# Rebalancing attention softmax-sum and max-tile work between the Vector and Pool engines, and reordering the expert GELU passes on the Scalar engine

A Trainium2 kernel in raw Bass, reviewed for correctness before it was run.

## The reference

~~~python
import numpy as np
import jax
import jax.numpy as jnp
def _softmax(x, axis=-1):
    return jax.nn.softmax(x, axis=axis)
def _gelu(x):
    return jax.nn.gelu(x, approximate=True)
def _silu(x):
    return jax.nn.silu(x)
def _sigmoid(x):
    return jax.nn.sigmoid(x)
def _layernorm(x, axis=-1, eps=1e-05):
    m = jnp.mean(x, axis=axis, keepdims=True)
    v = jnp.var(x, axis=axis, keepdims=True)
    return (x - m) / jnp.sqrt(v + eps)
def _scatter_add(tgt, idx, src, axis=0):
    return tgt.at[idx].add(src)
def _segment_sum(src, seg, n):
    return jax.ops.segment_sum(src, seg, n)
kernel_name = 'mk_recurrent_d1_jaxref_r8_4167d1'
def setup_inputs(seed: int=0):
    np.random.seed(seed)
    _w = jnp.asarray
    def _L0_attn_setup():
        import jax, jax.numpy as jnp
        import numpy as np
        L, H, D, DH, DF = (4, 16, 128, 64, 512)
        B, S = (4, 128)
        def layer_norm(x, g, b):
            mu = jnp.mean(x, axis=-1, keepdims=True)
            var = jnp.mean((x - mu) ** 2, axis=-1, keepdims=True)
            return (x - mu) * jax.lax.rsqrt(var + 1e-05) * g + b
        def pos_encoding(seq_len, d):
            pos = jnp.arange(seq_len - 1, -1, -1, dtype=jnp.float32)
            freq = 1.0 / 10000.0 ** (jnp.arange(0, d, 2, dtype=jnp.float32) / d)
            ang = pos[:, None] * freq[None, :]
            return jnp.concatenate([jnp.sin(ang), jnp.cos(ang)], axis=-1)
        key = jax.random.key(seed)
        ks = jax.random.split(key, 16)
        s = 0.02
        return {'x': jax.random.normal(ks[0], (B, S, D), jnp.float32), 'W_qkv': jax.random.normal(ks[1], (L, D, 3 * H * DH), jnp.float32) * s, 'W_r': jax.random.normal(ks[2], (L, D, H * DH), jnp.float32) * s, 'W_o': jax.random.normal(ks[3], (L, H * DH, D), jnp.float32) * s, 'u': jax.random.normal(ks[4], (H, DH), jnp.float32) * s, 'v': jax.random.normal(ks[5], (H, DH), jnp.float32) * s, 'ln1_g': jnp.ones((L, D), jnp.float32), 'ln1_b': jnp.zeros((L, D), jnp.float32), 'W_ff1': jax.random.normal(ks[6], (L, D, DF), jnp.float32) * s, 'b_ff1': jnp.zeros((L, DF), jnp.float32), 'W_ff2': jax.random.normal(ks[7], (L, DF, D), jnp.float32) * s, 'b_ff2': jnp.zeros((L, D), jnp.float32), 'ln2_g': jnp.ones((L, D), jnp.float32), 'ln2_b': jnp.zeros((L, D), jnp.float32)}
    _L0_attn_in = _L0_attn_setup()
    def _L0_ffn_setup():
        import jax, jax.numpy as jnp
        import numpy as np
        K = 2
        key = jax.random.key(seed)
        ks = jax.random.split(key, 6)
        B, S, D, U, E = (2, 256, 128, 512, 8)
        return {'x': jax.random.normal(ks[0], (B, S, D), dtype=jnp.float32), 'w_router': jax.random.normal(ks[1], (E, D), dtype=jnp.float32), 'w_up': jax.random.normal(ks[2], (E, U, D), dtype=jnp.float32), 'b_up': jax.random.normal(ks[3], (E, U), dtype=jnp.float32), 'w_down': jax.random.normal(ks[4], (E, D, U), dtype=jnp.float32), 'b_down': jax.random.normal(ks[5], (E, D), dtype=jnp.float32)}
    _L0_ffn_in = _L0_ffn_setup()
    _d = {'L0_attn_x': _L0_attn_in['x'], 'L0_attn_W_qkv': _L0_attn_in['W_qkv'], 'L0_attn_W_r': _L0_attn_in['W_r'], 'L0_attn_W_o': _L0_attn_in['W_o'], 'L0_attn_u': _L0_attn_in['u'], 'L0_attn_v': _L0_attn_in['v'], 'L0_attn_ln1_g': _L0_attn_in['ln1_g'], 'L0_attn_ln1_b': _L0_attn_in['ln1_b'], 'L0_attn_W_ff1': _L0_attn_in['W_ff1'], 'L0_attn_b_ff1': _L0_attn_in['b_ff1'], 'L0_attn_W_ff2': _L0_attn_in['W_ff2'], 'L0_attn_b_ff2': _L0_attn_in['b_ff2'], 'L0_attn_ln2_g': _L0_attn_in['ln2_g'], 'L0_attn_ln2_b': _L0_attn_in['ln2_b'], 'L0_ffn_w_router': _L0_ffn_in['w_router'], 'L0_ffn_w_up': _L0_ffn_in['w_up'], 'L0_ffn_b_up': _L0_ffn_in['b_up'], 'L0_ffn_w_down': _L0_ffn_in['w_down'], 'L0_ffn_b_down': _L0_ffn_in['b_down']}
    _x0 = _d['L0_attn_x']
    _d['L0_attn_x'] = jax.random.normal(jax.random.fold_in(jax.random.key(seed), 1), (2, 1024, 128), dtype=_x0.dtype)
    del _x0
    return _d
def reference(L0_attn_x, L0_attn_W_qkv, L0_attn_W_r, L0_attn_W_o, L0_attn_u, L0_attn_v, L0_attn_ln1_g, L0_attn_ln1_b, L0_attn_W_ff1, L0_attn_b_ff1, L0_attn_W_ff2, L0_attn_b_ff2, L0_attn_ln2_g, L0_attn_ln2_b, L0_ffn_w_router, L0_ffn_w_up, L0_ffn_b_up, L0_ffn_w_down, L0_ffn_b_down):
    def _L0_attn_ref(x, W_qkv, W_r, W_o, u, v, ln1_g, ln1_b, W_ff1, b_ff1, W_ff2, b_ff2, ln2_g, ln2_b):
        import jax, jax.numpy as jnp
        import numpy as np
        L, H, D, DH, DF = (4, 16, 128, 64, 512)
        B, S = (4, 128)
        def layer_norm(x, g, b):
            mu = jnp.mean(x, axis=-1, keepdims=True)
            var = jnp.mean((x - mu) ** 2, axis=-1, keepdims=True)
            return (x - mu) * jax.lax.rsqrt(var + 1e-05) * g + b
        def pos_encoding(seq_len, d):
            pos = jnp.arange(seq_len - 1, -1, -1, dtype=jnp.float32)
            freq = 1.0 / 10000.0 ** (jnp.arange(0, d, 2, dtype=jnp.float32) / d)
            ang = pos[:, None] * freq[None, :]
            return jnp.concatenate([jnp.sin(ang), jnp.cos(ang)], axis=-1)
        b, s_len, _ = x.shape
        r = pos_encoding(s_len, D)
        h = x
        inv_sqrt_d = 1.0 / jnp.sqrt(jnp.float32(DH))
        for i in range(L):
            qkv = h @ W_qkv[i]
            q, k, val = jnp.split(qkv, 3, axis=-1)
            q = q.reshape(b, s_len, H, DH)
            k = k.reshape(b, s_len, H, DH)
            val = val.reshape(b, s_len, H, DH)
            kr = (r @ W_r[i]).reshape(s_len, H, DH)
            AC = jnp.einsum('bqhd,bkhd->bhqk', q + u, k)
            BD = jnp.einsum('bqhd,khd->bhqk', q + v, kr)
            prob = jax.nn.softmax((AC + BD) * inv_sqrt_d, axis=-1)
            vec = jnp.einsum('bhqk,bkhd->bqhd', prob, val).reshape(b, s_len, H * DH)
            h = layer_norm(h + vec @ W_o[i], ln1_g[i], ln1_b[i])
            ff = jax.nn.relu(h @ W_ff1[i] + b_ff1[i]) @ W_ff2[i] + b_ff2[i]
            h = layer_norm(ff, ln2_g[i], ln2_b[i])
        return h
    def _L0_ffn_ref(x, w_router, w_up, b_up, w_down, b_down):
        import jax, jax.numpy as jnp
        import numpy as np
        K = 2
        logits = jnp.einsum('bsd,ed->bse', x, w_router)
        top_logits, idx = jax.lax.top_k(logits, K)
        router_weights = jax.nn.softmax(top_logits, axis=-1)
        h = jnp.einsum('eud,bsd->bseu', w_up, x) + b_up[None, None]
        h = jax.nn.gelu(h, approximate=False)
        y = jnp.einsum('edu,bseu->bsed', w_down, h) + b_down[None, None]
        y_k = jnp.take_along_axis(y, idx[..., None], axis=2)
        out = jnp.einsum('bskd,bsk->bsd', y_k, router_weights)
        return out
    x = L0_attn_x
    xn = _layernorm(x, axis=-1)
    s = _L0_attn_ref(xn, L0_attn_W_qkv, L0_attn_W_r, L0_attn_W_o, L0_attn_u, L0_attn_v, L0_attn_ln1_g, L0_attn_ln1_b, L0_attn_W_ff1, L0_attn_b_ff1, L0_attn_W_ff2, L0_attn_b_ff2, L0_attn_ln2_g, L0_attn_ln2_b)
    g = _silu(_L0_ffn_ref(xn, L0_ffn_w_router, L0_ffn_w_up, L0_ffn_b_up, L0_ffn_w_down, L0_ffn_b_down))
    x = x + s * g
    return x
_drawn_inputs = setup_inputs
def setup_inputs(seed=0):
    import zlib
    import numpy as np
    out = dict(_drawn_inputs(seed))
    spreads = {'L0_attn_ln1_g': (1.0, 0.2),
     'L0_attn_ln1_b': (0.0, 0.1),
     'L0_attn_b_ff1': (0.0, 0.1),
     'L0_attn_b_ff2': (0.0, 0.1),
     'L0_attn_ln2_g': (1.0, 0.2),
     'L0_attn_ln2_b': (0.0, 0.1)}
    factors = {'L0_attn_W_r': 177.495, 'L0_attn_u': 200.0, 'L0_attn_v': 188.149, 'L0_ffn_b_down': 8.0}
    for name, (base, spread) in spreads.items():
        noise = np.random.default_rng([zlib.crc32(name.encode()), seed]).standard_normal(out[name].shape)
        drawn = base * np.exp(spread * noise) if base else spread * noise
        out[name] = jnp.asarray(drawn.astype(out[name].dtype))
    for name, factor in factors.items():
        out[name] = (out[name] * factor).astype(out[name].dtype)
    return out
~~~

## The kernel before

This version passed the check below.

Parts that the change does not touch are left out, as marked.

~~~python
from contextlib import ExitStack
import concourse.bass as bass
from concourse import mybir
LAYERS, BATCH, SEQ, D, HEADS, DH, FF = 4, 2, 1024, 128, 16, 64, 512
EXPERTS, UP = 8, 512
PAIRS = HEADS // 2
KT = SEQ // 128
HALF = 512
TOK = BATCH * SEQ
MX_TILES = 32
PROJ = [("k", 0), ("k", 1), ("q", 0), ("q", 1)]
PROJ_AT = {6: 0, 8: 1, 11: 2, 13: 3}
MX_AT = ["", "", "", "bc", "abc", "ab", "abc", "ab", "abc", "ab", "abc", "ab", "abc", "ab", "abc", "ab"]
FIRST_MX_AT = ["abc", "abc", "ab", "", "", "abc", "abc", "abc", "abc", "abc", "abc", "abc", "abc", "abc", "abc", "ab"]
BEFORE = 24
POOL_BOTH = (4, 6, 10, 12, 14)
DONE = 8 * (HEADS - 2)
RC_AT = 7
SPLIT_AT = 4
EXP0 = 64
TAIL_AT = 1
SUM_AT = 9
def build(nc, a, out_t):
    f32 = mybir.dt.float32
    f32r = mybir.dt.float32r
    ALU = mybir.AluOpType
    ACT = mybir.ActivationFunctionType
    AX = mybir.AxisListType.X
    SCALE = DH ** -0.5
    EPS = 1e-5
    ctx = ExitStack()
    with ctx:
        def sb(name, shape, dt=f32):
            return ctx.enter_context(nc.sbuf_tensor(name, shape, dt))
        def sem(name):
            return ctx.enter_context(nc.semaphore(name))
        xn_dram = nc.dram_tensor("xn_scratch", [BATCH + 1, D, SEQ], f32).ap()
        g_dram = nc.dram_tensor("gate_scratch", [BATCH, D, SEQ], f32).ap()
        route_dram = nc.dram_tensor("route_scratch", [EXPERTS, TOK], f32).ap()
        v_dram = nc.dram_tensor("v_scratch", [KT, 128, HEADS * DH], f32).ap()
        c_dram = nc.dram_tensor("c_scratch", [HEADS, 2, SEQ], f32).ap()
        rowsum_dram = nc.dram_tensor("rowsum_scratch", [PAIRS, 2, SEQ], f32).ap()
        ident = sb("ident", [128, 128])
        r_hi = sb("r_hi", [D, SEQ], f32r)
        r_lo = sb("r_lo", [D, SEQ], f32r)
        sel = sb("sel", [2 * HEADS, PAIRS, 128], f32r)
        ones = sb("ones", [128, 64])
        zeros = sb("zeros", [128, HALF])
        hT = sb("hT", [D, SEQ])
        h_hi = sb("h_hi", [D, SEQ], f32r)
        h_lo = sb("h_lo", [D, SEQ], f32r)
        big = sb("big", [128, 8 * SEQ])
        probs = sb("probs", [128, 4, HALF])
        acc = sb("acc", [128, 2, 2, HALF])
        w_o = sb("w_o", [128, PAIRS, D])
        w_f1 = sb("w_f1", [D, FF])
        w_f2 = sb("w_f2", [128, 4, D])
        par = sb("par", [D, 9])
        q1 = sb("q1", [128, 2, 2, SEQ], f32r)
        q2 = sb("q2", [128, 2, 2, SEQ], f32r)
        k1 = sb("k1", [128, 2, 2, SEQ], f32r)
        k2 = sb("k2", [128, 2, 2, SEQ], f32r)
        qm = sb("qm", [128, 2, SEQ], f32r)
        kq_hi = sb("kq_hi", [128, 2, SEQ], f32r)
        kq_lo = sb("kq_lo", [128, 2, SEQ], f32r)
        v_slot = sb("v_slot", [128, 2, KT, 128])
        w_raw = sb("w_raw", [D, 3, 128])
        w_hi = sb("w_hi", [D, 3, 128], f32r)
        w_lo = sb("w_lo", [D, 3, 128], f32r)
        mx = sb("mx", [128, 2, 2, 4, 2])
        mx_all = sb("mx_all", [128, 2, 2, 4])
        m_hl = sb("m_hl", [128, 2, 2, 2, 4], f32r)
        srow = sb("srow", [128, SEQ])
        rc = sb("rc", [128, 128])
        rcp = sb("rcp", [128, 128])
        rc_hi = sb("rc_hi", [128, 128], f32r)
        rc_lo = sb("rc_lo", [128, 128], f32r)
        rrow = sb("rrow", [2 * HEADS, SEQ], f32r)
        rrow_last = sb("rrow_last", [4, SEQ], f32r)
        sel_last = sb("sel_last", [4, 128], f32r)
        bst = sb("bst", [128, 4, 6])
        mv = sb("mv", [128, 4, 2])
        var4 = sb("var4", [128, 4])
        rs_l = sb("rs_l", [128, 4])
        rs_y = sb("rs_y", [128, 4])
        rs_t = sb("rs_t", [128, 3, 4])
        rstd = sb("rstd", [128, 4])
        c_hl = sb("c_hl", [HEADS, 2, SEQ], f32r)
        wku = sb("wku", [D, HEADS])
        wrv = sb("wrv", [D, HEADS])
        bias_e = sb("bias_e", [128, 2, 5])
        lg = sb("lg", [128, 16, EXPERTS])
        w_rt = sb("w_rt", [D, EXPERTS])
        rt3 = sb("rt3", [128, 16])
        vecT = big[:, :].rearrange("p (a n) -> p a n", a=PAIRS)
        st_wv, st_rT, st_out, st_x, st_wk, st_wr, st_u, st_v = (big[:, SEQ * i:SEQ * (i + 1)] for i in range(8))
        wv_hi, wv_lo = k1[:, 1, 0, :], k1[:, 1, 1, :]
        c_first = [t[:, i, :].bitcast(f32) for t in (kq_hi, kq_lo) for i in range(2)]
        st_val = (st_wk, st_wr, st_u, st_v)
        hid = big[:, 0:4 * SEQ].rearrange("p (f n) -> p f n", f=4)
        flat_acc = acc[:, :, :, :].rearrange("p a b n -> p (a b n)")
        flat_probs = probs[:, :, :].rearrange("p a n -> p (a n)")
        xT = flat_acc[:, 0:SEQ]
        yT = flat_probs[:, 0:SEQ].rearrange("p (t n) -> p t n", n=128)
        xn = big[:, 0:TOK]
        gacc = big[:, TOK:2 * TOK]
        gate_b = [big[:, TOK * (2 + i):TOK * (3 + i)] for i in range(2)]
        e_up = [w_f1[:, :], w_f2[:, :, :].rearrange("p a n -> p (a n)")]
        e_dn = [w_o[:, 0:4, :], w_o[:, 4:8, :]]
        e_h = [probs, acc[:, :, :, :].rearrange("p a b n -> p (a b) n")]
        flat = lambda x: x[:, :, :, :].rearrange("p a b n -> p (a b n)")
        xn_hi, xn_lo = flat(k2)[:, 0:TOK], flat(k2)[:, TOK:2 * TOK]
        e_w = [[flat(q2)[:, (2 * i + j) * SEQ:(2 * i + j + 1) * SEQ] for j in range(2)] for i in range(2)]
        e_hid = [[flat(x)[:, i * TOK:(i + 1) * TOK].rearrange("p (f n) -> p f n", f=4) for x in (q1, k1)] for i in range(2)]
        e_tmp = v_slot[:, 0, 0:4, :].rearrange("p a n -> p (a n)")
        rt1, rt2 = (srow[:, 128 * i:128 * (i + 1)].rearrange("p (t e) -> p t e", t=16) for i in range(2))
        tie = srow[:, 256:256 + EXPERTS * EXPERTS].rearrange("p (e j) -> p e j", e=EXPERTS)
        route_t = v_slot[0:EXPERTS, :, :, :].rearrange("p a b n -> p (a b n)")
        cmp_a = gate_b[0][:, 0:1024].rearrange("p (t e j) -> p t e j", t=16, e=EXPERTS)
        cmp_b = gate_b[0][:, 1024:2048].rearrange("p (t e j) -> p t e j", t=16, e=EXPERTS)
        sel_last_raw = gate_b[1][0:4, 1024:1152]
        sel_raw = gate_b[1][0:2 * HEADS, 0:1024]
        bank = [ctx.enter_context(nc.psum_tensor(f"bank{i}", [128, HALF], f32)) for i in range(4)]
        mxp = ctx.enter_context(nc.psum_tensor("mxp", [128, 2, HALF], f32))
        pv = ctx.enter_context(nc.psum_tensor("pv", [128, HALF], f32))
        pj = ctx.enter_context(nc.psum_tensor("pj", [128, HALF], f32))
        acc_bank = [pv, pj]
        first_bank = [pj, pv, bank[2], bank[3]]
        consts = sem("consts_loaded")
        ready0 = sem("constants_ready")
        seeded = sem("semaphores_seeded")
        x_in = sem("x_loaded")
        ln_t, ln_var, ln_rs, ln_y, ln_b, ln_out = (sem(s) for s in (
            "ln_transposed", "ln_variance", "ln_rstd", "ln_normalised", "ln_back", "ln_out"))
        dve_chain, act_chain = sem("dve_chain"), sem("act_chain")
        xn_out = sem("xn_stored")
        lg_done, route_ln, route_ex, route_g, route_tr, route_cp, route_out = (sem(s) for s in (
            "logits", "route_sub", "route_exp", "route_gates", "route_transposed", "route_copied", "route_stored"))
        e_in = [sem("expert_weights0"), sem("expert_weights1")]
        gate_in = [sem("expert_gate0"), sem("expert_gate1")]
        wv_chain, wv_split = sem("wv_hi_done"), sem("wv_split")
        ones_in = sem("ones_rows_loaded")
        xn_chain, xn_split = sem("xn_hi_done"), sem("xn_split")
        ew_chain, ew_split = sem("expert_hi_done"), sem("expert_split")
        ghi_done, glo_done = sem("gelu_hi_done"), sem("gelu_lo_done")
        up_done, gelu_done, down_done, mo_acc = (sem(s) for s in ("up_done", "gelu_done", "down_done", "expert_added"))
        sig, gfin, g_out = sem("sigmoid_done"), sem("gate_final"), sem("gate_stored")
        h_in = sem("h_loaded")
# ... lines 149 to 168 left out
        SEEDS = [(exp_done, EXP0 + 4), (pv_done, 2), (add_done[0], 2), (add_done[1], 2), (sum_cp, 1), (pv_ev, 1),
                 (sum_mm, 3), (sum_out, 1), (k2_rows, 1), (qm_rows, 1), (score_tiles, 1), (mx_mm, 1), (mx_red, 2),
                 (st_done, 1), (op_done, 1), (f2_mm, 1),
                 (proj, 1), (w_split, 1), (m_row[0], 1), (m_row[1], 1),
                 (mo_acc, 8), (gelu_done, 4), (down_done, 2), (fin_done, 2), (res_out, 16)]
        block = ctx.enter_context(nc.Block())
        @block.sync
        def _(sp):
# ... lines 177 to 191 left out
            def expert_weights(s, e):
                sp.dma_start(e_up[s], a["w_upT"][e]).then_inc(e_in[s], 16)
                sp.dma_start(e_dn[s], a["w_downT"][e].rearrange("(c p) d -> p c d", p=128)).then_inc(e_in[s], 16)
                sp.dma_start(bias_e[:, s, :], a["bias_e"][e]).then_inc(e_in[s], 16)
            def load_c_weights(l, wk, u, wr, v):
                sp.dma_start(wk, a["W_k"][l]).then_inc(cw_in, 16)
# ... lines 198 to 365 left out
        def _(pe):
# ... lines 367 to 392 left out
            for t in range(16):
                last = nc.tensor.transpose(bank[t // 4][0:EXPERTS, (t % 4) * 128:(t % 4 + 1) * 128], lg[:, t, :], ident[:, :])
                if t % 4 == 3:
                    last.then_inc(route_tr, 1)
            pe.wait_ge(route_cp, 4)
            pe.wait_ge(xn_split, 1)
            with pe.Fori(0, EXPERTS // 2) as ep:
                for s in range(2):
                    e = ep * 2 + s
                    def up(tc):
                        ts = slice(tc * HALF, (tc + 1) * HALF)
                        for f in range(4):
                            pe.wait_ge(gelu_done, (e * 4 + tc) * 4 + f + 1)
                            fs = slice(f * 128, (f + 1) * 128)
                            nc.tensor.matmul(bank[f][:, :], e_w[s][0][:, fs], xn_hi[:, ts], start=True, stop=False)
                            nc.tensor.matmul(bank[f][:, :], e_w[s][0][:, fs], xn_lo[:, ts], start=False, stop=False)
                            nc.tensor.matmul(bank[f][:, :], e_w[s][1][:, fs], xn_hi[:, ts], start=False, stop=True)\
                                .then_inc(up_done, 1)
                    def down(tc):
                        pe.wait_ge(mo_acc, e * 4 + tc + 7)
                        pe.wait_ge(glo_done, (e * 4 + tc) * 4 + 4)
                        hi, lo = e_hid[tc % 2]
                        for f in range(4):
                            fs = slice(HALF + f * 128, HALF + (f + 1) * 128)
# ... lines 417 to 448 left out
            def scores(n, s, i):
# ... lines 450 to 454 left out
                ks, qs = slice(kt * 128, (kt + 1) * 128), slice(half * HALF, (half + 1) * HALF)
                nc.tensor.matmul(bank[i % 4][:, :], k1[:, s, h, ks], q1[:, s, h, qs], start=True, stop=False)
                nc.tensor.matmul(bank[i % 4][:, :], k2[0:68, s, h, ks], q2[0:68, s, h, qs],
                                 start=False, stop=True).then_inc(st_done, 1)
            def sums(n, half):
# ... lines 460 to 463 left out
            def unit(g, p, s, prev=True, proj2=True, nxt=True):
# ... lines 465 to 467 left out
                for step in range(16):
                    half, kt = step // 8, step % 8
                    tiles = (MX_AT[step] if prev else FIRST_MX_AT[step]) if nxt else ""
                    if proj2 and step in PROJ_AT:
                        i = PROJ_AT[step]
# ... lines 473 to 510 left out
            with pe.Fori(0, BATCH) as b:
                with pe.Fori(0, LAYERS) as l:
# ... lines 513 to 523 left out
                    for half in range(2):
                        hs = slice(half * HALF, (half + 1) * HALF)
                        nc.tensor.matmul(bank[half][0:HEADS, :], wku[:, :], hT[:, hs], start=True, stop=False)
                        nc.tensor.matmul(bank[half][0:HEADS, :], wrv[:, :], st_rT[:, hs], start=False, stop=True)\
                            .then_inc(c_mm, 1)
                    pe.wait_ge(wv_split, g + 1)
                    t = 0
                    for i in range(16):
                        if i >= 4:
                            pe.wait_ge(v_ev, 16 * g + i - 3)
                        b_i = (i + 2) % 4
                        if i in (2, 3):
                            pe.wait_ge(c_lo_done, 2 * g + i - 1)
                        if i in (0, 1):
                            pe.wait_ge(lo_done, 4 * n0 + i + 3)
                        ks, cs = slice((i // 2) * 128, (i // 2 + 1) * 128), slice((i % 2) * HALF, (i % 2 + 1) * HALF)
                        nc.tensor.matmul(bank[b_i][:, :], h_hi[:, ks], wv_hi[:, cs], start=True, stop=False)
                        nc.tensor.matmul(bank[b_i][:, :], h_hi[:, ks], wv_lo[:, cs], start=False, stop=False)
                        nc.tensor.matmul(bank[b_i][:, :], h_lo[:, ks], wv_hi[:, cs], start=False, stop=True).then_inc(v_mm, 1)
                        if i >= 8:
                            for _ in range(2):
                                max_tile(n0, 0, t)
                                t += 1
                    pe.wait_ge(w_split, n0 + 3)
                    for i in range(4):
                        pe.wait_ge(lo_done, 4 * (n0 + 1) + max(i - 1, 0))
                        project(n0 + 1, i, dst=acc_bank[1 - i % 2])
                        for _ in range(2):
                            max_tile(n0, 0, t)
                            t += 1
                    pe.wait_ge(v_ev, 16 * g + 16)
                    pe.wait_ge(lo_done, 4 * (n0 + 1) + 4)
                    scores(n0, 0, 0)
                    scores(n0, 0, 1)
                    with pe.Fori(0, 1) as p:
                        unit(g, p, 0, prev=False)
                    with pe.Fori(0, 2) as j:
                        unit(g, j * 2 + 1, 1)
                        unit(g, j * 2 + 2, 0)
                    with pe.Fori(5, 6) as p:
                        unit(g, p, 1)
                    with pe.Fori(6, 7) as p:
                        unit(g, p, 0, proj2=False)
                    with pe.Fori(7, 8) as p:
                        unit(g, p, 1, proj2=False, nxt=False)
                    pe.wait_ge(sum_cp, 2 * (n0 + 7) + 2)
                    sums(n0 + 7, 1)
                    pe.wait_ge(rrow_in, 32 * g + 32)
                    pe.wait_ge(exp_done, EXP0 + 32 * (n0 + PAIRS) + 4)
                    for i in range(2 * PAIRS + 3):
                        if i < 2 * PAIRS:
                            if i >= 4:
                                pe.wait_ge(vec_norm, 2 * PAIRS * g + i - 3)
                            hs = slice((i % 2) * HALF, (i % 2 + 1) * HALF)
                            if i < 2 * PAIRS - 2:
                                nc.tensor.matmul(bank[i % 4][:, :], sel[:, i // 2, :], rrow[:, hs],
                                                 start=True, stop=True).then_inc(bc_mm, 1)
                            else:
                                if i == 2 * PAIRS - 2:
                                    pe.wait_ge(rrow_last_in, 32 * g + 32)
                                nc.tensor.matmul(bank[i % 4][:, :], sel_last[:, :], rrow_last[:, hs],
                                                 start=True, stop=True).then_inc(bc_mm, 1)
                        if i == 3:
                            pe.wait_ge(weights_in, 64 * g + 64)
                            pe.wait_ge(sum_cp, 2 * (n0 + PAIRS) + 1)
                            pe.wait_ge(pv_ev, 2 * (n0 + PAIRS) + 1)
                        if i >= 3:
                            o = i - 3
                            pe.wait_ge(vec_norm, 2 * PAIRS * g + o + 1)
                            last = nc.tensor.matmul(acc_bank[o % 2][:, :], w_o[:, o // 2, :],
                                                    vecT[:, o // 2, (o % 2) * HALF:(o % 2 + 1) * HALF],
                                                    start=(o < 2), stop=(o >= 2 * PAIRS - 2))
                            if o >= 2 * PAIRS - 2:
                                last.then_inc(op_done, 1)
                    H = 4 * g + 4
                    for half in range(2):
                        pe.wait_ge(x1_done, 2 * g + half + 1)
                        ln(H + half, half)
                    def ff1(half):
                        pe.wait_ge(ln_out, H + half + 1)
                        for f in range(4):
                            if half:
                                pe.wait_ge(f1_act, 8 * g + f + 1)
                            nc.tensor.matmul(bank[f][:, :], w_f1[:, f * 128:(f + 1) * 128],
                                             hT[:, half * HALF:(half + 1) * HALF], start=True, stop=True).then_inc(f1_mm, 1)
                    def ff2(half):
                        pe.wait_ge(f1_act, 8 * g + 4 * half + 4)
                        hs = slice(half * HALF, (half + 1) * HALF)
                        for f in range(4):
                            last = nc.tensor.matmul(acc_bank[half][:, :], w_f2[:, f, :], hid[:, f, hs], start=(f == 0), stop=(f == 3))
                        last.then_inc(f2_mm, 1)
                    ln_back(H, 0)
                    ff1(0)
                    ln_back(H + 1, 1)
                    ff2(0)
                    ff1(1)
                    pe.wait_ge(x2_done, 2 * g + 1)
                    ln(H + 2, 0)
                    ff2(1)
                    ln_back(H + 2, 0)
                    pe.wait_ge(x2_done, 2 * g + 2)
                    ln(H + 3, 1)
                    ln_back(H + 3, 1)
        @block.scalar
        def _(act):
            def ln(H, half, out, scale=1.0, bias=0.0):
                act.wait_ge(ln_var, H + 1)
                nc.scalar.activation(rs_l[:, :], var4[:, :], ACT.Ln).then_inc(act_chain, 1)
                act.wait_ge(act_chain, H + 1)
                nc.scalar.activation(rs_y[:, :], rs_l[:, :], ACT.Exp, scale=-0.5).then_inc(ln_rs, 1)
            def ln_finish(H, half, out, scale=1.0, bias=0.0):
                act.wait_ge(ln_b, H + 1)
                nc.scalar.activation(out, mxp[:, half, :], ACT.Identity, scale=scale, bias=bias).then_inc(ln_out, 1)
            act.wait_ge(seeded, 1)
            nc.scalar.preload_act_table_set("natural_log_exp_and_others")
            act.wait_ge(consts, 96)
            nc.scalar.activation(r_hi[:, :], st_rT, ACT.Copy).then_inc(ready0, 1)
            for b in range(BATCH):
                for half in range(2):
                    ln(2 * b + half, half, None)
                for half in range(2):
                    ln_finish(2 * b + half, half, xn[:, b * SEQ + half * HALF:b * SEQ + (half + 1) * HALF])
            act.wait_ge(route_ln, 1)
            nc.scalar.activation(rt1[:, :, :], rt1[:, :, :], ACT.Exp).then_inc(route_ex, 1)
            for i in range(4):
                act.wait_ge(route_tr, i + 1)
                nc.scalar.activation(route_t[:, i * HALF:(i + 1) * HALF], bank[i][0:EXPERTS, :], ACT.Copy).then_inc(route_cp, 1)
            with act.Fori(0, EXPERTS // 2) as ep:
                for s in range(2):
                    e = ep * 2 + s
                    act.wait_ge(e_in[s], ep * 48 + 48)
                    for tc in range(4):
                        act.wait_ge(down_done, e * 4 + tc + 1)
                        for f in range(5):
                            if f < 4:
                                act.wait_ge(up_done, (e * 4 + tc) * 4 + f + 1)
                                nc.scalar.activation(e_h[tc % 2][:, f, :], bank[f][:, :], ACT.Gelu,
                                                     bias=bias_e[:, s, f:f + 1]).then_inc(gelu_done, 1)
                            if f > 0:
                                act.wait_ge(gelu_done, (e * 4 + tc) * 4 + f + 4)
                                nc.scalar.activation(e_hid[tc % 2][0][:, f - 1, :], e_h[tc % 2][:, f - 1, :], ACT.Copy)\
                                    .then_inc(ghi_done, 1)
            act.wait_ge(mo_acc, 4 * EXPERTS + 8)
            nc.scalar.activation(gate_b[0], gacc, ACT.Sigmoid).then_inc(sig, 1)
            def hi_half(m, i, src=pj):
                kq, c = i // 2, i % 2
                if i == 0:
                    act.wait_ge(k2_rows, 64 * m + 1)
                    act.wait_ge(qm_rows, 32 * m + 1)
                    act.wait_ge(score_tiles, 160 * m + 1)
                act.wait_ge(proj, 4 * m + i + 2)
                nc.scalar.activation(kq_hi[:, kq, c * HALF:(c + 1) * HALF], src[:, :], ACT.Copy).then_inc(hi_done, 1)
            def unit(g, p, prev=True, proj2=True):
                n = g * PAIRS + p
                for step in range(16):
                    act.wait_ge(pv_done, 16 * n + step + 1)
                    for h in range(2):
                        act.wait_ge(add_done[h], 16 * n + step + 1)
                        i = 2 * step + h
                        act.wait_ge(st_done, 32 * n + i + 2)
                        nc.scalar.activation(probs[:, i % 4, :], bank[i % 4][:, :], ACT.Exp, scale=SCALE).then_inc(exp_done, 1)
                    if prev and step == 0:
                        evacuate(n - 1, p - 1, 1)
                    if step == 8:
                        evacuate(n, p, 0)
                    if proj2 and step in PROJ_AT:
                        hi_half(n + 2, PROJ_AT[step])
                    if prev and step == TAIL_AT + 1:
                        sum_copy(n - 1, 1)
                    if step == SUM_AT + 1:
                        sum_copy(n, 0)
            def evacuate(n, p, half):
                act.wait_ge(pv_done, 16 * n + 8 * half + 10)
                nc.scalar.activation(big[:, bass.ds(p * SEQ + half * HALF, HALF)], pv[:, :], ACT.Copy).then_inc(pv_ev, 1)
            def sum_copy(n, half):
                act.wait_ge(sum_mm, 2 * n + half + 4)
                if half == 0:
                    act.wait_ge(sum_out, 32 * n + 1)
                nc.scalar.activation(srow[:, half * HALF:(half + 1) * HALF], pj[:, :], ACT.Copy).then_inc(sum_cp, 1)
            nc.scalar.preload_act_table_set("natural_log_exp_and_others")
            act.wait_ge(gfin, 1)
            for b in range(BATCH):
                act.dma_start(g_dram[b], gacc[:, b * SEQ:(b + 1) * SEQ]).then_inc(g_out, 16)
            with act.Fori(0, BATCH) as b:
                with act.Fori(0, LAYERS) as l:
                    g = b * LAYERS + l
                    n0 = g * PAIRS
                    act.wait_ge(h_in, b * 16 + 16)
                    act.wait_ge(ln_out, 4 * g + 4)
                    for half in range(2):
                        hs = slice(half * HALF, (half + 1) * HALF)
                        nc.scalar.activation(h_hi[:, hs], hT[:, hs], ACT.Copy).then_inc(hh_done, 1)
                    for i in range(4):
                        hi_half(n0, i, first_bank[i])
                    for half in range(2):
                        act.wait_ge(c_mm, 2 * g + half + 1)
                        nc.scalar.activation(c_hl[:, 0, half * HALF:(half + 1) * HALF], bank[half][0:HEADS, :], ACT.Copy)\
                            .then_inc(c_hi_done, 1)
                    for i in range(16):
                        t, c = i // 2, i % 2
                        act.wait_ge(v_mm, 16 * g + i + 1)
                        if t >= 4 and c == 0:
                            act.wait_ge(v_out[t % 4], 32 * g + 16)
                        nc.scalar.activation(st_val[t % 4][:, c * HALF:(c + 1) * HALF], bank[(i + 2) % 4][:, :],
                                             ACT.Copy).then_inc(v_ev, 1)
                        if c:
                            act.wait_ge(v_ev, 16 * g + i + 1)
                            act.dma_start(v_dram[t], st_val[t % 4]).then_inc(v_out[t % 4], 16)
                    for i in range(4):
                        hi_half(n0 + 1, i, acc_bank[1 - i % 2])
                    with act.Fori(0, 1) as p:
                        unit(g, p, prev=False)
                    with act.Fori(0, 4) as j:
                        unit(g, j + 1)
                    with act.Fori(5, 6) as p:
                        unit(g, p)
                    with act.Fori(6, 7) as p:
                        unit(g, p, proj2=False)
                    with act.Fori(7, 8) as p:
                        unit(g, p, proj2=False)
                    evacuate(n0 + 7, 7, 1)
                    sum_copy(n0 + 7, 1)
                    H = 4 * g + 4
                    act.wait_ge(weights_in, 64 * g + 64)
                    for half in range(2):
                        ln(H + half, half, None)
                    def relu(half):
                        hs = slice(half * HALF, (half + 1) * HALF)
                        for f in range(4):
                            act.wait_ge(f1_mm, 8 * g + 4 * half + f + 1)
                            nc.scalar.activation(hid[:, f, hs], bank[f][:, :], ACT.Relu, bias=par[:, 5 + f:6 + f])\
                                .then_inc(f1_act, 1)
                    def ff_out(half):
                        act.wait_ge(f2_mm, 2 * g + half + 2)
                        nc.scalar.activation(xT[:, half * HALF:(half + 1) * HALF], acc_bank[half][:, :], ACT.Identity,
                                             bias=par[:, 4:5]).then_inc(x2_done, 1)
                    ln_finish(H, 0, hT[:, 0:HALF], par[:, 0:1], par[:, 1:2])
                    relu(0)
                    ln_finish(H + 1, 1, hT[:, HALF:SEQ], par[:, 0:1], par[:, 1:2])
                    ff_out(0)
                    relu(1)
                    ln(H + 2, 0, None)
                    ff_out(1)
                    ln_finish(H + 2, 0, hT[:, 0:HALF], par[:, 2:3], par[:, 3:4])
                    ln(H + 3, 1, None)
                    ln_finish(H + 3, 1, hT[:, HALF:SEQ], par[:, 2:3], par[:, 3:4])
        @block.vector
        def _(dve):
            def ln(H, half, chain):
                def link(ins, k):
                    ins.then_inc(dve_chain, 1)
                    dve.wait_ge(dve_chain, H * 6 + k)
                dve.wait_ge(ln_t, H + 1)
                for i in range(4):
                    last = nc.vector.bn_stats(bst[:, i, :], mxp[:, half, i * 128:(i + 1) * 128])
                link(last, 1)
                nc.vector.memset(rs_t[:, 2, :], 0.0)
                for i in range(4):
                    last = nc.vector.bn_aggr(mv[:, i, :], bst[:, i, :])
                link(last, 2)
                nc.vector.tensor_scalar(var4[:, :], mv[:, :, 1], EPS, None, ALU.add).then_inc(ln_var, 1)
                dve.wait_ge(ln_var, H + 1)
                dve.wait_ge(ln_rs, H + 1)
                link(nc.vector.tensor_tensor(rs_t[:, 0, :], rs_y[:, :], rs_y[:, :], ALU.mult), 3)
                link(nc.vector.tensor_tensor(rs_t[:, 1, :], rs_t[:, 0, :], var4[:, :], ALU.mult), 4)
                link(nc.vector.tensor_scalar(rs_t[:, 0, :], rs_t[:, 1, :], -0.5, 1.5, ALU.mult, ALU.add), 5)
                link(nc.vector.tensor_tensor(rstd[:, :], rs_y[:, :], rs_t[:, 0, :], ALU.mult), 6)
                for i in range(4):
                    last = nc.vector.tensor_scalar(yT[:, half * 4 + i, :], mxp[:, half, i * 128:(i + 1) * 128],
                                                   mv[:, i, 0:1], rstd[:, i:i + 1], ALU.subtract, ALU.mult)
                last.then_inc(ln_y, 1)
            dve.wait_ge(seeded, 1)
# ... lines 796 to 842 left out
            RC = WC0 + 2
            def gelu_lo(s, u, tc):
                for f in range(4):
                    dve.wait_ge(ghi_done, u * 4 + f + 1)
                    nc.vector.tensor_tensor(e_hid[tc % 2][1][:, f, :], e_h[tc % 2][:, f, :],
                                            e_hid[tc % 2][0][:, f, :].bitcast(f32), ALU.subtract).then_inc(glo_done, 1)
            def add_expert(s, u, tc):
                ts = slice(tc * HALF, (tc + 1) * HALF)
                dve.wait_ge(down_done, u + 3)
                dve.wait_ge(mo_acc, u + 8)
                nc.vector.scalar_tensor_tensor(e_tmp, acc_bank[tc % 2][:, :], bias_e[:, s, 4:5], gate_b[s][:, ts],
                                               op0=ALU.add, op1=ALU.mult).then_inc(wc_chain, 1)
                dve.wait_ge(wc_chain, u + RC + 1)
# ... lines 856 to 902 left out
            def unit(g, p, prev=True, proj2=True, nxt=True):
# ... lines 904 to 906 left out
                for step in range(16):
                    half, kt = step // 8, step % 8
                    tiles = (MX_AT[step] if prev else FIRST_MX_AT[step]) if nxt else ""
                    for _ in range(len(tiles) - tiles.count("c")):
                        max_reduce(*next(queue))
                    pr, ac = probs[:, 2 * step % 4, :], acc[:, half, 0, :]
                    if step not in POOL_BOTH:
                        dve.wait_ge(exp_done, EXP0 + 32 * n + 2 * step + 5)
                    if kt == 0:
                        dve.wait_ge(sum_mm, 2 * n + half + 2)
                        nc.vector.tensor_copy(ac, pr).then_inc(add_done[0], 1)
                    elif step not in POOL_BOTH:
                        dve.wait_ge(add_done[0], 16 * n + step + 2)
                        nc.vector.tensor_tensor(ac, ac, pr, ALU.add).then_inc(add_done[0], 1)
# ... lines 921 to 926 left out
            with dve.Fori(0, BATCH) as b:
                with dve.Fori(0, LAYERS) as l:
# ... lines 929 to 936 left out
                    for half in range(2):
                        dve.wait_ge(c_hi_done, 2 * g + half + 1)
                        hs = slice(half * HALF, (half + 1) * HALF)
                        nc.vector.tensor_tensor(c_hl[:, 1, hs], bank[half][0:HEADS, :], c_hl[:, 0, hs].bitcast(f32), ALU.subtract)\
                            .then_inc(c_lo_done, 1)
                    for t in range(16):
# ... lines 943 to 955 left out
                    for i in range(2 * PAIRS):
# ... lines 957 to 962 left out
                        dve.wait_ge(bc_mm, 2 * PAIRS * g + i + 1)
                        nc.vector.tensor_tensor(v, bank[i % 4][:, :], v, ALU.mult).then_inc(vec_norm, 1)
                    for half in range(2):
                        hs = slice(half * HALF, (half + 1) * HALF)
# ... lines 967 to 979 left out
        def _(pool):
# ... lines 981 to 1011 left out
            def unit(g, p, split2):
                n = g * PAIRS + p
                for step in range(16):
                    half, kt = step // 8, step % 8
                    if step in POOL_BOTH:
                        pool.wait_ge(exp_done, EXP0 + 32 * n + 2 * step + 5)
                        pool.wait_ge(add_done[0], 16 * n + step + 2)
# ... lines 1019 to 1054 left out
def kernel(**inputs):
# ... lines 1056 to 1065 left out
    sel_last = np.tile(np.repeat(np.eye(2, dtype=np.float32), 64, axis=1), (2, 1))
# ... lines 1067 to 1071 left out
    arrays = {
# ... lines 1073 to 1086 left out
        "w_downT": c(x["ffn_w_down"].transpose(0, 2, 1)),
        "bias_e": c(np.concatenate([chunks(x["ffn_b_up"], 4), x["ffn_b_down"].reshape(EXPERTS, D, 1)], axis=2)),
    }
    nc = bacc.Bacc("TRN2", target_bir_lowering=False, num_devices=1)
    args = {k: nc.dram_tensor("in_" + k, v.shape, _mybir.dt.from_np(v.dtype), kind="ExternalInput").ap()
            for k, v in arrays.items()}
    out = nc.dram_tensor("out_T", (D, TOK), _mybir.dt.float32, kind="ExternalOutput").ap()
# ... lines 1094 to 1097 left out
~~~

## The change

The change moves two more of the sixteen probability-sum additions per attention unit from the Vector engine to Pool and respaces them. The 32 score-maximum tiles are redistributed over the steps so that Vector has extra tiles in steps where Pool takes its addition. In the expert phase the Scalar engine now runs all four GELU activations of a token chunk before the four high-part copies. This frees the PSUM banks earlier for the next up-projection.

~~~diff
--- before.py
+++ after.py
@@ -9,12 +9,12 @@
 TOK = BATCH * SEQ
 MX_TILES = 32
 PROJ = [("k", 0), ("k", 1), ("q", 0), ("q", 1)]
 PROJ_AT = {6: 0, 8: 1, 11: 2, 13: 3}
-MX_AT = ["", "", "", "bc", "abc", "ab", "abc", "ab", "abc", "ab", "abc", "ab", "abc", "ab", "abc", "ab"]
+MX_AT = ["", "", "", "bc", "abc", "abc", "ab", "abc", "ab", "abc", "abc", "ab", "abc", "ab", "abc", "a"]
 FIRST_MX_AT = ["abc", "abc", "ab", "", "", "abc", "abc", "abc", "abc", "abc", "abc", "abc", "abc", "abc", "abc", "ab"]
 BEFORE = 24
-POOL_BOTH = (4, 6, 10, 12, 14)
+POOL_BOTH = (4, 5, 7, 9, 11, 12, 14)
 DONE = 8 * (HEADS - 2)
 RC_AT = 7
 SPLIT_AT = 4
 EXP0 = 64
@@ -653,17 +653,16 @@
                     e = ep * 2 + s
                     act.wait_ge(e_in[s], ep * 48 + 48)
                     for tc in range(4):
                         act.wait_ge(down_done, e * 4 + tc + 1)
-                        for f in range(5):
-                            if f < 4:
-                                act.wait_ge(up_done, (e * 4 + tc) * 4 + f + 1)
-                                nc.scalar.activation(e_h[tc % 2][:, f, :], bank[f][:, :], ACT.Gelu,
-                                                     bias=bias_e[:, s, f:f + 1]).then_inc(gelu_done, 1)
-                            if f > 0:
-                                act.wait_ge(gelu_done, (e * 4 + tc) * 4 + f + 4)
-                                nc.scalar.activation(e_hid[tc % 2][0][:, f - 1, :], e_h[tc % 2][:, f - 1, :], ACT.Copy)\
-                                    .then_inc(ghi_done, 1)
+                        for f in range(4):
+                            act.wait_ge(up_done, (e * 4 + tc) * 4 + f + 1)
+                            nc.scalar.activation(e_h[tc % 2][:, f, :], bank[f][:, :], ACT.Gelu,
+                                                 bias=bias_e[:, s, f:f + 1]).then_inc(gelu_done, 1)
+                        for f in range(4):
+                            act.wait_ge(gelu_done, (e * 4 + tc) * 4 + f + 5)
+                            nc.scalar.activation(e_hid[tc % 2][0][:, f, :], e_h[tc % 2][:, f, :], ACT.Copy)\
+                                .then_inc(ghi_done, 1)
             act.wait_ge(mo_acc, 4 * EXPERTS + 8)
             nc.scalar.activation(gate_b[0], gacc, ACT.Sigmoid).then_inc(sig, 1)
             def hi_half(m, i, src=pj):
                 kq, c = i // 2, i % 2
~~~

## The check

The check is the build for the chip, then a run in the instruction-level simulator with its race detector on. The run must end, and the outputs must be finite and agree with the reference within bounds. The ways it can end:

A. it passes
B. a data race: two accesses to the same memory (SBUF, PSUM or DRAM) that nothing orders, a PSUM bank conflict among them
C. a semaphore race: a wait that different increments can meet, or an increment or clear that is not ordered with a wait and can change what the wait sees
D. deadlock or hang: instructions wait on each other for ever, whether the build finds the cycle, the simulator stops, or the run times out
E. NaN or inf turns up in an output or on the way
F. wrong values: finite, but they differ from the reference by more than the check allows
G. a read of memory that was never written or still holds another tile's data, or an access out of bounds
H. the build refuses the kernel: no space, an operand or instruction that the hardware rules do not allow, or a check of the builder such as low-precision accumulation
I. the chip stops the program with an error

## The review, before the run

**Expert phase.** `gelu_done` is seeded with 4, so GELU f of chunk u brings it to 4u+f+5. The new copy waits for `(e * 4 + tc) * 4 + f + 5`, exactly its own GELU. The old code waited `f + 4` with f shifted by one, which is the same number.
- PE `up` waits 4u+f+1, which is the previous chunk's GELU on that bank. This is unchanged.
- `ghi_done` still rises in f order, so `gelu_lo` is unaffected.
- Reuse of `e_h[tc % 2]` and `e_hid` stays behind `down_done >= u+1` (seed 2, so down u-2). `down` itself waits `glo_done`.
- No GELU depends on a copy of its own chunk, so no cycle appears.

**Max tiles.** The new `MX_AT` has 12 a, 12 b and 8 c, which is 32 = `MX_TILES`. The cumulative count by step is 2, 5, 8, 10, 13, 15, 18, 21, 23, 26, 28, 31, 32 from step 3 on. It is never behind the old schedule and at most one tile ahead. Consecutive "abc" steps already occur in `FIRST_MX_AT`. PE and Vector read the same strings, so `mx_mm` and `mx_red` totals agree. No deadlock is visible.

**Pool additions, counts.** `add_done[0]` is seeded with 2, and the addition of step s should bring it to 16n+s+3. Each step still gives one increment, so totals match.
- Steps 4→5 and 11→12 are Pool after Pool, with `pool.wait_ge(add_done[0], 16 * n + step + 2)` between them.
- Where Vector follows Pool at steps 6, 10, 13 and 15, it waits `add_done[0] >= 16n+step+2` first. These are safe.

**Pool additions, step 7 into step 8.** This place deserves the least trust. At kt == 0 Vector runs
`dve.wait_ge(sum_mm, 2 * n + half + 2)` then `nc.vector.tensor_copy(ac, pr).then_inc(add_done[0], 1)`
with no wait on `add_done[0]`. The old tuple held neither 7 nor 15, so Vector made the increment before each kt == 0 step and its program order sufficed. The new tuple holds 7.

Everything visible that holds Vector's step 8 back, its `max_reduce` calls apart:
- `sum_mm >= 2n+3` is the previous unit's second sum, long finished.
- `exp_done >= EXP0+32n+21` is exp 16. The Scalar engine issues exp 16 after `add_done[0] >= 16n+9`, which is step 6, not step 7.
- The `add_done[1]` wait guards exp 17, which Vector does not wait for.
- PE's scores and PV for step 8 do not involve Pool's step 7. The half-0 sum comes later, at `SUM_AT = 9`.

Pool's step-7 increment and Vector's step-8 increment are therefore unordered. With the value at 16n+9, either can make it 16n+10.

The Scalar engine's step 9 waits `add_done[0] >= 16n+10`, meaning that step 7 has finished reading. Vector's copy can satisfy that instead. Exp 18 then overwrites `probs[:, 2, :]`, the slot Pool's step 7 reads (2·7 % 4 = 2). The half-0 row sum presumably waits for the same value before reading `acc[:, 0, 0, :]`.

Lag is plausible. Pool handles two two-input additions in each of steps 4, 5 and 7, and the Trainium skill's GPSIMD reference puts such an add at about twice Vector's time. Even if Pool wins in one timing, nothing enforces it.

Steps 15→0 remain Vector to Vector. Pool's step 9 waits 16n+11 with its own step 7 behind it, so it needs both increments. Vector's step 10 waits 16n+12, also unambiguous. Only the value 16n+10 is ambiguous.

**Data, shapes, numerics.** Vector's step-8 copy touches `acc[:, 1, 0, :]` and probs slot 0, while Pool's step 7 touches `acc[:, 0, 0, :]` and slot 2, so those two instructions do not collide. The damage goes through the semaphore. No shape, dtype or allocation changes. Addition order within a sum is kept.

The omitted Vector lines 921 to 926 could in principle hold a wait on Pool, but the old schedule needed none there. A semaphore checker should object at the ambiguous count. A purely data-based checker would report the probs slot.

A 10%, B 19%, C 64%, D 3%, E 0.5%, F 2%, G 0.5%, H 0.5%, I 0.5%.

Forecast: C

## The result

The version failed with a semaphore race.

~~~text
SemaphoreRace: DVE (I-7284) increments semaphore 178:sum_added0 from 10 to 11 and is not ordered after Activation (I-5173)'s wait for it >= 10, which can be met by Pool (I-8542) (incremented it to 10) and also by this update: on hardware the wait may pass after either.
~~~

## The repair

A later version passed the same check. Against the failing version:

~~~diff
--- before.py
+++ after.py
@@ -7,19 +7,19 @@
 KT = SEQ // 128
 HALF = 512
 TOK = BATCH * SEQ
 MX_TILES = 32
 PROJ = [("k", 0), ("k", 1), ("q", 0), ("q", 1)]
 PROJ_AT = {6: 0, 8: 1, 11: 2, 13: 3}
 MX_AT = ["", "", "", "bc", "abc", "abc", "ab", "abc", "ab", "abc", "abc", "ab", "abc", "ab", "abc", "a"]
 FIRST_MX_AT = ["abc", "abc", "ab", "", "", "abc", "abc", "abc", "abc", "abc", "abc", "abc", "abc", "abc", "abc", "ab"]
 BEFORE = 24
-POOL_BOTH = (4, 5, 7, 9, 11, 12, 14)
+POOL_BOTH = (4, 5, 9, 11, 12, 14)
 DONE = 8 * (HEADS - 2)
 RC_AT = 7
 SPLIT_AT = 4
 EXP0 = 64
 TAIL_AT = 1
 SUM_AT = 9
 def build(nc, a, out_t):
     f32 = mybir.dt.float32
     f32r = mybir.dt.float32r
~~~

## Why

**The lines.** The change puts 7 into `POOL_BOTH = (4, 5, 7, 9, 11, 12, 14)`. Step 7's addition into `acc[:, 0, 0, :]`, with its increment of `add_done[0]`, then moves from Vector to Pool. Vector's step 8 has kt == 0 and takes the branch `dve.wait_ge(sum_mm, 2 * n + half + 2)` followed by `nc.vector.tensor_copy(ac, pr).then_inc(add_done[0], 1)`. Unlike the `elif` branch, it has no `dve.wait_ge(add_done[0], 16 * n + step + 2)`. Before the change, Vector made the step 7 increment itself, so its own program order kept step 8 behind step 7.

**The arithmetic.** `add_done[0]` is seeded with 2 and each step adds one, so step s takes it to 16n + s + 3.
- For n = 0, step 7 takes it from 9 to 10, which is Pool's increment in the message. Step 8 takes it from 10 to 11, which is Vector's.
- The Scalar engine waits for `16 * n + step + 1`. That is 10 at step 9, h = 0, which is the wait in the message.
- The numbers place the report in the first unit: batch 0, layer 0, p = 0. This takes `sum_added0` to be `add_done[0]`. The declaration is left out, but every number fits.

**Why the two are unordered.** Vector's step 8 waits for `exp_done` 85 at n = 0. The seed is 68 and exp i brings it to 69 + i, so this is exp 16. The Scalar engine issues exp 16 after `add_done[0]` reaches 9, which is step 6. Nothing in that chain contains Pool's step 7. From 9, whichever of Pool and Vector increments first makes 10.

In the simulated run Pool came first. The checker objected because Vector's increment could have met the same wait.

**What the wait protects.** The step 9 wait comes before exp 18, which writes `probs[:, 18 % 4, :]`, slot 2. Pool's step 7 reads `probs[:, 2 * 7 % 4, :]`, also slot 2. If Vector's increment met the wait, exp 18 could overwrite data that Pool had still to add.

**The repair.** It changes one line: `POOL_BOTH = (4, 5, 9, 11, 12, 14)`. Vector again performs steps 7 and 8. Its step 7 waits for `16 * n + 9`, so step 6 is counted first, and step 8 follows on the same engine. The value 10 then always means that step 7 is done. This is a cure: the missing order exists again, and no wait was loosened.

**What has nothing to do with it.** The new `MX_AT` and the split of the GELU loop remain in the version that passed. So do the other Pool steps, the adjacent pairs 4, 5 and 11, 12 included. In the repaired version, at each place where an addition on Pool stands next to one on Vector or Pool, the later one waits on `add_done[0]` for `16 * n + step + 2`, the count that includes the earlier one.

**An alternative, not run.** Keep step 7 on Pool and add `dve.wait_ge(add_done[0], 16 * n + step + 2)` to the kt == 0 branch. At step 8 it asks for 16n + 10. At n = 0, step 0 it asks for 2, which the seed gives.

**What is not settled.** No run shows Vector's increment coming first, or a wrong output. The lines of `sums` that might wait on the same count are left out, so harm to the row sum through that reader cannot be worked out.

## On a chip

Yes, it can do harm: if Vector's step 8 copy completes before Pool's step 7 addition, exp 18 may overwrite probs slot 2 under Pool's read and the softmax denominator comes out wrong. The Trainium skill's SBUF page makes such a delay of Pool plausible, since a Vector instruction in a 2-port mode, or one with two SBUF inputs against a Pool instruction that reads SBUF, can block Pool for its whole length. This rests on the code and that page; no chip run is shown.

## The review in hindsight

The review was right in place, mechanism and letter. The deciding step was to look at the kt == 0 branch as the one Vector branch "with no wait on `add_done[0]`", and then to list what else could hold step 8 back. Tracing exp 16 to the Scalar engine's wait for 16n+9 showed that this indirect path stops at step 6.

Working out that 16n+10 is the single ambiguous value gives the tool's numbers for n = 0 when Pool comes first, which the review left open: Pool to 10, Vector from 10 to 11, a Scalar wait for 10. The remark that nothing enforces the order "even if Pool wins in one timing" also matches the run, in which Pool did come first.

Its safe findings on `MX_AT`, the GELU loop and the adjacent Pool pairs are borne out by the repaired version, which keeps them all and passes. There is no flaw of weight. The statement that Pool does two additions in those steps rests on the tuple's name, because the body is left out, but the verdict does not depend on it.

## What to carry to other kernels

When work moves to another engine and both engines increment one counting semaphore, check that each increment is ordered behind the one before it, for example by a wait or, where both are on compute instructions of one engine, by its program order, wherever a wait for a count in between must mean one particular increment. An increment that relied on its engine's program order needs some other order, such as an explicit wait, once its predecessor has moved. Look first at the special trips of the loop, such as the first of a group, whose branch may lack the wait that the ordinary trips have. A run in which the increments land in the intended order does not show that the order is enforced.
